# A change to a kernel

A Trainium2 kernel in raw Bass. Each change is traced through the code before it is run; then its result is given, and at the end why.

## The inputs

From the reference program:

~~~python
kernel_name = 'mk_prb_d1_jaxref_r4_5c1961'
~~~

The reference program's inputs, by name, type and shape:

~~~text
L0_attn_hidden_states: float32 [4, 1024, 256]
L0_attn_attn_norm_w: float32 [256]
L0_attn_Wq: float32 [256, 128]
L0_attn_Wk: float32 [256, 128]
L0_attn_Wv: float32 [256, 256]
L0_attn_Wg: float32 [256, 256]
L0_attn_Wgk1: float32 [256, 16]
L0_attn_Wgk2: float32 [16, 128]
L0_attn_bgk2: float32 [128]
L0_attn_gnorm_w: float32 [64]
L0_attn_Wo: float32 [256, 256]
L0_attn_mlp_norm_w: float32 [256]
L0_attn_W_gate: float32 [256, 704]
L0_attn_W_up: float32 [256, 704]
L0_attn_W_down: float32 [704, 256]
L0_ffn_norm_scale: float32 [256]
L0_ffn_w_router: float32 [8, 256]
L0_ffn_w_up: float32 [8, 1408, 256]
L0_ffn_w_down: float32 [8, 256, 704]
~~~

## The kernel

This version passes the check below. Parts that the changes do not touch are left out, as marked.

~~~python
from contextlib import ExitStack
import concourse.bass as bass
from concourse import mybir
ALU = mybir.AluOpType
ACT = mybir.ActivationFunctionType
AX = mybir.AxisListType.X
RMAX = bass.bass_isa.ReduceOp.max
F32 = mybir.dt.float32
F32R = mybir.dt.float32r
F16 = mybir.dt.float16
I32 = mybir.dt.int32
P = 128
U = 4
XS = 1024.0
WS = 8192.0
TINY = 1e-12
class Tile:
    def __init__(self, h, q):
        self.h, self.q = h, q
        self.i = h * U + q
    def back(self, k):
        d = (self.q - k) // U
        return Tile(self.h + d if d else self.h, (self.q - k) % U)
def wait(eng, sem, value):
    if isinstance(value, int) and value <= 0:
        return
    eng.wait_ge(sem, value)
def rep(ap, axis, n):
    a = ap.unsqueeze(axis)
    shape = list(a.shape)
    shape[axis] = n
    return a.to_broadcast(shape)
def program(nc, x, wqk, wvg, wgk1t, wgk2, bgk2, gnw, anw, mnw, fnw, wr, wo, wup, wdn, out):
    NTOK, D = x.shape
    NT = NTOK // P
    KD = D // P
    E = wr.shape[2]
    NH, TOPK, CH = 4, 2, 64
    DK, DV = wqk.shape[2] // 2, wvg.shape[2] // 2
    dk, dv = DK // NH, DV // NH
    QSCALE = float(dk) ** -0.5
    GSCALE = 1.0 / 16.0
    BT = 1024 // P
    R = E + 1
    NUP = wup.shape[3]
    HID = NUP // 2
    KH = (HID + P - 1) // P
    HT = HID - (KH - 1) * P
    MT = (NTOK * TOPK + E * (P - 1)) // P
    TT = NT + MT
    NSLOT = MT * P
    SL = [(0, 256), (256, 256), (512, HID - 512)]
    UPH, UPL, DNH, DNL = 0, KD * NUP, 2 * KD * NUP, 2 * KD * NUP + KH * D
    RW = DNL + KH * D
    ROW2 = NTOK + P
    assert KD == 2 and KH == 6 and NT == U * E and P == NH * dk and P == 2 * CH
    rows = nc.dram_tensor("rows", (ROW2 + NTOK, D), F32, kind="Internal").ap()
    meta = nc.dram_tensor("meta", (NSLOT, 2), I32, kind="Internal").ap()
    with ExitStack() as ctx:
        def sb(name, shape, dt=F32):
            return ctx.enter_context(nc.sbuf_tensor(name, shape, dt))
        made = {}
        def sem(name):
            if name not in made:
                made[name] = ctx.enter_context(nc.semaphore(name))
            return made[name]
        bank = [ctx.enter_context(nc.psum_tensor(f"bank{n}", [P, 512], F32)) for n in range(8)]
        ident = sb("ident", [P, P])
# ... lines 69 to 114 left out
        def over(name, shape, dt=F32):
            n = 4
            for s in shape[1:]:
                n *= s
            t = nc.alloc_sbuf_tensor_at(name, shape, dt, offset=place[0])
            place[0] += (n + 31) // 32 * 32
            assert place[0] <= wall0 + R * RW * 2
            return t
        CQ, CK, CV, CR, CO = DK, 2 * DK, 3 * DK, 3 * DK + 2 * DV, 3 * DK + 2 * DV + E
# ... lines 124 to 133 left out
        hmask = over("hmask", [P, NH])
        smask = over("smask", [P, P])
        keep = over("keep", [P, NT + 1])
        xin = over("xin", [P, U, D])
        xn = over("xn", [P, U, D])
        xs = over("xs", [P, U, D])
        st = over("st", [P, 6])
        mv = over("mv", [P, 2, 2])
        sd = over("sd", [P, 2, 2])
        ve = over("ve", [P, 2])
        half = over("half", [P, NH])
        xr = over("xr", [P, 2, D])
# ... lines 146 to 152 left out
        bs = over("bs", [P, P])
        eb = over("eb", [P, 2, P])
        enb = over("enb", [P, P])
# ... lines 156 to 161 left out
        gs = over("gs", [P, 2, DV])
        at = over("at", [P, NH, P])
        ken = over("ken", [P, 2, 2, P])
        tst = over("tst", [P, dv])
        fac = over("fac", [P, 1])
        sbd = over("sbd", [P, 2, NH, dv])
# ... lines 168 to 171 left out
        sig = over("sig", [P, DV])
# ... lines 173 to 175 left out
        oh_ = over("ogT_h", [P, 2, P], F32R)
        ol_ = over("ogT_l", [P, 2, P], F32R)
        x2 = over("x2", [P, 2, D])
        sq2 = over("sq2", [P, D])
        s2 = over("s2", [P, 2])
        r2 = over("r2", [P, 2])
        n_sb = over("n_sb", [P, 2, D])
# ... lines 183 to 211 left out
        NCST = 14 + 4 + NH + 8
        def part(r, first, n, p=P):
            return wall[0:p, bass.ds(r, 1), first:first + n].rearrange("p o n -> p (o n)")
        def up_ap(e, lo, k):
            return part(e, (UPH, UPL)[lo] + k * NUP, NUP)
        def dn_ap(e, lo):
            return part(e, (DNH, DNL)[lo], KH * D)
# ... lines 219 to 236 left out
        def phase1_done(eng):
            eng.wait_ge(sem("wo_done"), NT)
            eng.wait_ge(sem("n_ready"), NT)
            eng.wait_ge(sem("og1_ready"), NT)
            eng.wait_ge(sem("base_ready"), NT)
            for s in range(2):
                eng.wait_ge(sem(f"row_out{s}"), 16 * NT // 2)
                eng.wait_ge(sem(f"n_out{s}"), 16 * NT // 2)
                eng.wait_ge(sem(f"base_out{s}"), 16 * NT // 2)
        @block.sync
        def _(sp):
# ... lines 248 to 260 left out
            sp.wait_ge(sem("fill_ready"), 1)
            sp.dma_start(rows[NTOK:NTOK + P, :], zrow[:]).then_inc(sem("fill_out"), 16)
            def load(t):
                wait(sp, sem("xs_ready"), t.i - U + 1)
                wait(sp, sem("xr_ready"), t.i - U + 1)
                sp.dma_start(xin[:, t.q, :], x[bass.ds(t.i * P, P), :]).then_inc(sem(f"x_in{t.q}"), 16)
            def body(h, q, i):
                l = Tile(h, q)
                if i + 2 < NT:
                    load(l.back(-2))
                if i < NT:
                    sp.wait_ge(sem("xr_ready"), l.i + 1)
                    sp.dma_start(rows[bass.ds(l.i * P, P), :], xr[:, q % 2, :]).then_inc(sem(f"row_out{q % 2}"), 16)
                d = l.back(4)
                if 0 <= i - 4 < NT:
                    sp.wait_ge(sem("n_ready"), d.i + 1)
                    sp.dma_start(rows[bass.ds(d.i * P + ROW2, P), :], n_sb[:, d.q % 2, :]).then_inc(sem(f"n_out{d.q % 2}"), 16)
                    sp.wait_ge(sem("base_ready"), d.i + 1)
                    sp.dma_start(out[bass.ds(d.i * P, P), :], b_sb[:, d.q % 2, :]).then_inc(sem(f"base_out{d.q % 2}"), 16)
            def weights(e):
                sp.wait_ge(sem("up_lo"), 2 * e)
                sp.dma_start(stage_u[:], wup[bass.ds(e, 1), :, :, :].rearrange("o k p n -> p (o k) n")).then_inc(sem("stage_u_in"), 16)
                sp.wait_ge(sem("dn_lo"), e)
                sp.dma_start(stage_d[:, 0:KH - 1, :], wdn[bass.ds(e, 1), 0:(KH - 1) * P, :].rearrange("o (c p) n -> p (o c) n", p=P)).then_inc(sem("stage_d_in"), 16)
                sp.dma_start(stage_d[0:HT, KH - 1, :], wdn[bass.ds(e, 1), (KH - 1) * P:HID, :].rearrange("o p n -> (o p) n")).then_inc(sem("stage_d_in"), 16)
# ... lines 286 to 290 left out
                for q in range(U):
                    body(h, q, 2 * U + q)
            weights(1)
            for i in range(NT - U, NT + 4):
                body(i // U, i % U, i)
            with sp.Fori(2, R) as e:
                weights(e)
            for q in range(U):
                sp.wait_ge(sem(f"meta_out{q}"), 16 * NT * TOPK // U)
            sp.dma_start(meta_sb[:], meta.rearrange("(j p) c -> p j c", p=P)).then_inc(sem("meta_in"), 16)
        @block.gpsimd
        def _(pool):
# ... lines 303 to 346 left out
            def allreduce(col):
                g.partition_all_reduce(am[:, col:col + 1], pr[:, col:col + 1], P, RMAX).then_inc(sem("am_up" if col == 0 else "am_dn"), 1)
            def body(h, q, i):
                l = Tile(h, q)
                a, c, d = l.back(1), l.back(3), l.back(4)
                if 0 <= i - 3 < NT:
                    pool.wait_ge(sem("rh_ready"), c.i + 1)
                    wait(pool, sem("og1_ready"), c.i)
                    g.tensor_tensor(rhp[:], rh[:], half[:], ALU.pow).then_inc(sem("rhp_ready"), 1)
                if i < NT:
                    pool.wait_ge(sem("ve_ready"), 2 * l.i + 2)
                    wait(pool, sem("xr_ready"), l.i - 1)
                    g.tensor_tensor(sd[:, q % 2, :], ve[:], half[:, 0:2], ALU.pow).then_inc(sem("sd_ready"), 1)
                if 0 <= i - 4 < NT:
                    pool.wait_ge(sem("s2e_ready"), d.i + 1)
                    wait(pool, sem("n_ready"), d.i - 1)
                    g.tensor_tensor(r2[:, d.q % 2:d.q % 2 + 1], s2e[:, d.q % 2:d.q % 2 + 1], half[:, 0:1], ALU.pow).then_inc(sem("r2_ready"), 1)
                if 0 <= i - 3 < NT:
                    pool.wait_ge(sem("og1_ready"), c.i + 1)
                    wait(pool, sem("t2_done"), c.i - 1)
                    g.tensor_tensor(og[:, c.q % 2, :], og1[:], gs[:, c.q % 2, :], ALU.mult).then_inc(sem("og_ready"), 1)
                if 0 <= i - 4 < NT:
                    pool.wait_ge(sem("x2_ready"), d.i + 1)
                    wait(pool, sem(f"base_out{(d.q + 1) % 2}"), 8 * (d.i - 1 - (d.q + 1) % 2) + 16)
                    g.tensor_tensor(b_sb[:, d.q % 2, :], x2[:, d.q % 2, :], xs[:, d.q, :], ALU.add).then_inc(sem("base_ready"), 1)
                if i < NT:
                    pool.wait_ge(sem("xn_ready"), l.i + 1)
                    wait(pool, sem("base_ready"), l.i - U + 1)
                    g.tensor_tensor(xs[:, q, :], xin[:, q, :], xn[:, q, :], ALU.add).then_inc(sem("xs_ready"), 1)
                if 0 <= i - 1 < NT:
                    pool.wait_ge(sem("qe_ready"), a.i + 1)
                    wait(pool, sem("a_done"), a.i - 1)
                    g.tensor_tensor(qbd[:, a.q % 2, :, :], rep(qe[:, a.q % 2, :], 1, NH), rep(hmask[:], 2, P), ALU.mult).then_inc(sem("qbd_ready"), 1)
            for i in range(2 * U):
                body(i // U, i % U, i)
# ... lines 382 to 386 left out
            with pool.Fori(2, NT // U) as h:
                for q in range(U):
                    body(h, q, 2 * U + q)
            for i in range(NT, NT + 4):
                body(i // U, i % U, i)
            phase1_done(pool)
            pool.wait_ge(sem("fill_out"), 16)
            pool.wait_ge(sem("added"), 16)
            pool.wait_ge(sem("slots_ready"), 2)
            def step(h, q, i, e=None, more=True):
                t = Tile(h, q)
                x_, w = t.back(2), t.back(6)
                def scales():
                    g.tensor_copy(tabslot[:, x_.q, :], tab[:, bass.ds(x_.i, 1), :].rearrange("p o c -> p (o c)")).then_inc(sem("tab_ready"), 1)
# ... lines 401 to 445 left out
        def _(act):
# ... lines 447 to 451 left out
            def hi_up(e, k):
                act.wait_ge(sem("fu_ready"), e + 1)
                s.activation(up_ap(e, 0, k), stage_u[:, k, :], ACT.Copy, scale=fu[:, k:k + 1]).then_inc(sem("up_hi"), 1)
            def hi_dn(e):
                act.wait_ge(sem("fd_ready"), e + 1)
                s.activation(dn_ap(e, 0), stage_d[:].rearrange("p c n -> p (c n)"), ACT.Copy, scale=fd[:]).then_inc(sem("dn_hi"), 1)
            def body(h, q, i):
                l = Tile(h, q)
                a, b, c, d = l.back(1), l.back(2), l.back(3), l.back(4)
                A, B, C = 0 <= i - 1 < NT, 0 <= i - 2 < NT, 0 <= i - 3 < NT
                lp, ap, bp, cp, dp = q % 2, a.q % 2, b.q % 2, c.q % 2, d.q % 2
                if C:
                    act.wait_ge(sem("o_done"), c.i + 1)
                    wait(act, sem("ss_ready"), c.i)
                    s.activation(sq[:], bank[5][:, 0:DV], ACT.Square).then_inc(sem("sq_ready"), 1)
                if B:
                    act.wait_ge(sem("kt_done"), b.i + 1)
                    wait(act, sem("m_done"), b.i - 1)
                    s.activation(ken[0:CH, bp, 0, :], bank[4][0:CH, P:2 * P], ACT.Copy).then_inc(sem("ken_ready"), 1)
                    s.activation(ken[CH:P, bp, 1, :], bank[4][CH:P, P:2 * P], ACT.Copy).then_inc(sem("ken_ready"), 1)
                if 0 <= i - 4 < NT:
                    act.wait_ge(sem("x2_ready"), d.i + 1)
                    s.activation(sq2[:], x2[:, dp, :], ACT.Square, accum_out=s2[:, dp:dp + 1]).then_inc(sem("s2_ready"), 1)
                    act.wait_ge(sem("r2_ready"), d.i + 1)
                    wait(act, sem(f"n_out{1 - dp}"), 8 * (d.i - 1 - (1 - dp)) + 16)
                    s.activation(n_sb[:, dp, :], x2[:, dp, :], ACT.Copy, scale=r2[:, dp:dp + 1]).then_inc(sem("n_ready"), 1)
                if A:
                    act.wait_ge(sem("qk_done"), a.i + 1)
                    s.activation(au[:], bank[1][:, 0:P], ACT.Abs, bias=bgk[:]).then_inc(sem("au_ready"), 1)
                    act.wait_ge(sem("au_ready"), a.i + 1)
                    s.activation(e1[:], au[:], ACT.Exp, scale=-1.0).then_inc(sem("e1_ready"), 1)
                    act.wait_ge(sem("e1_ready"), a.i + 1)
                    wait(act, sem("gl_ready"), a.i)
                    s.activation(le[:], e1[:], ACT.Ln, bias=ones[:, 0:1]).then_inc(sem("le_ready"), 1)
                if i < NT:
                    act.wait_ge(sem("t1_done"), l.i + 1)
                    wait(act, sem("vg_done"), l.i - 1)
                    s.activation(xh[:, lp].rearrange("p k n -> p (k n)"), bank[0][:, 0:D], ACT.Copy).then_inc(sem("xh_ready"), 1)
                if A:
                    act.wait_ge(sem("bs_ready"), a.i + 1)
                    wait(act, sem("st_steps"), 5 * (a.i - 1))
                    s.activation(eb[:, ap, :], bs[:], ACT.Exp, scale=GSCALE).then_inc(sem("eb_ready"), 1)
                    wait(act, sem("ke_ready"), a.i)
                    s.activation(enb[:], bs[:], ACT.Exp, scale=-GSCALE).then_inc(sem("enb_ready"), 1)
                    act.wait_ge(sem("vg_done"), a.i + 1)
                    wait(act, sem("m_done"), a.i - 1)
                    wait(act, sem("o_done"), a.i - 1)
                    s.activation(v_sb[:, ap, :], bank[2][:, 0:DV], ACT.Copy).then_inc(sem("v_ready"), 1)
                if C:
                    act.wait_ge(sem("t2_done"), c.i + 1)
                    wait(act, sem("wo_done"), c.i)
                    s.activation(oh_[:].rearrange("p k n -> p (k n)"), bank[6][:, 0:D], ACT.Copy).then_inc(sem("oh_ready"), 1)
                if A:
                    wait(act, sem("lg_ready"), a.i)
                    s.activation(eg[:], bank[2][:, DV:2 * DV], ACT.Exp, scale=-1.0).then_inc(sem("eg_ready"), 1)
                    act.wait_ge(sem("eg_ready"), a.i + 1)
                    wait(act, sem("sig_ready"), a.i)
                    s.activation(gs1[:], eg[:], ACT.Ln, bias=ones[:, 0:1]).then_inc(sem("lg_ready"), 1)
                    act.wait_ge(sem("lg_ready"), a.i + 1)
                    wait(act, sem("gs_ready"), a.i)
                    s.activation(sig[:], gs1[:], ACT.Exp, scale=-1.0).then_inc(sem("sig_ready"), 1)
            for i in range(2 * U):
                body(i // U, i % U, i)
# ... lines 515 to 519 left out
            with act.Fori(2, NT // U) as h:
                for q in range(U):
                    body(h, q, 2 * U + q)
            for i in range(NT, NT + 4):
                body(i // U, i % U, i)
            act.wait_ge(sem("rt_ex"), 1)
            s.activation(ex[:].rearrange("p t e -> p (t e)"), sc2[:].rearrange("p t e -> p (t e)"), ACT.Exp).then_inc(sem("ex_ready"), 1)
            act.wait_ge(sem("rt_em2"), 1)
            s.activation(em2[:], m2[:], ACT.Exp).then_inc(sem("ex_ready"), 1)
            phase1_done(act)
            def step(h, q, i, e=None, more=True):
# ... lines 531 to 560 left out
        def _(dve):
# ... lines 562 to 578 left out
            def amax_up(e, n):
                dve.wait_ge(sem("stage_u_in"), (e + 1) * 16)
                v.tensor_reduce(pm[:], stage_u[:], AX, ALU.max, apply_absolute_value=True).then_inc(sem("pm_steps"), 1)
                dve.wait_ge(sem("pm_steps"), 2 * e + 1)
                v.tensor_tensor(pmn[:], pm[:], nabs[:, n, :], ALU.mult).then_inc(sem("pm_steps"), 1)
                dve.wait_ge(sem("pm_steps"), 2 * e + 2)
                v.tensor_reduce(pr[:, 0:1], pmn[:], AX, ALU.max).then_inc(sem("pr_up"), 1)
            def amax_dn(e):
                dve.wait_ge(sem("stage_d_in"), (e + 1) * 32)
                v.tensor_reduce(pr[:, 1:2], stage_d[:].rearrange("p c n -> p (c n)"), AX, ALU.max, apply_absolute_value=True).then_inc(sem("pr_dn"), 1)
            def scale_up(e, nw):
                n = sem("su_steps")
                dve.wait_ge(sem("am_up"), e + 1)
                v.tensor_scalar(amg[:, 0:1], am[:, 0:1], TINY, None, ALU.max).then_inc(n, 1)
                dve.wait_ge(n, 3 * e + 1)
                v.reciprocal(ia[:, 0:1], amg[:, 0:1]).then_inc(n, 1)
                v.tensor_scalar(ext[:, 0, bass.ds(e, 1)], amg[:, 0:1], 1.0 / (WS * XS), None, ALU.mult).then_inc(n, 1)
                dve.wait_ge(n, 3 * e + 3)
                v.tensor_scalar(fu[:], nw[:], ia[:, 0:1], WS, ALU.mult, ALU.mult).then_inc(sem("fu_ready"), 1)
                v.tensor_scalar(ext[:, 1, bass.ds(e, 1)], ia[:, 0:1], 0.5 / (WS * XS), None, ALU.mult).then_inc(sem("kap_ready"), 1)
            def scale_dn(e):
                n = sem("sd_steps")
                dve.wait_ge(sem("am_dn"), e + 1)
                v.tensor_scalar(amg[:, 1:2], am[:, 1:2], TINY, None, ALU.max).then_inc(n, 1)
                dve.wait_ge(n, 4 * e + 1)
                v.reciprocal(ia[:, 1:2], amg[:, 1:2]).then_inc(n, 1)
                v.tensor_tensor(am2[:], amg[:, 0:1], amg[:, 0:1], ALU.mult).then_inc(n, 1)
                dve.wait_ge(n, 4 * e + 3)
                v.tensor_scalar(fd[:], ia[:, 1:2], WS, None, ALU.mult).then_inc(sem("fd_ready"), 1)
                v.tensor_scalar(ext[:, 2, bass.ds(e, 1)], am2[:], amg[:, 1:2], 2.0 / WS, ALU.mult, ALU.mult).then_inc(n, 1)
            def lo_up(e, k):
                dve.wait_ge(sem("up_hi"), 2 * e + k + 1)
                v.scalar_tensor_tensor(up_ap(e, 1, k), stage_u[:, k, :], fu[:, k:k + 1], up_ap(e, 0, k), ALU.mult, ALU.subtract).then_inc(sem("up_lo"), 1)
            def lo_dn(e):
                dve.wait_ge(sem("dn_hi"), e + 1)
                v.scalar_tensor_tensor(dn_ap(e, 1), stage_d[:].rearrange("p c n -> p (c n)"), fd[:], dn_ap(e, 0), ALU.mult, ALU.subtract).then_inc(sem("dn_lo"), 1)
            def body(h, q, i):
                l = Tile(h, q)
                a, b, c, d = l.back(1), l.back(2), l.back(3), l.back(4)
                A, B, C = 0 <= i - 1 < NT, 0 <= i - 2 < NT, 0 <= i - 3 < NT
                lp, ap, bp, cp, dp = q % 2, a.q % 2, b.q % 2, c.q % 2, d.q % 2
                if i < NT:
                    n = sem("ln_steps")
                    dve.wait_ge(sem(f"x_in{q}"), 16 * h + 16)
                    v.bn_stats(st[:], xin[:, q, :]).then_inc(n, 1)
                    dve.wait_ge(n, 2 * l.i + 1)
                if C:
                    dve.wait_ge(sem("sq_ready"), c.i + 1)
                    v.tensor_reduce(ss[:], sq[:].rearrange("p (h e) -> p h e", h=NH), AX, ALU.add).then_inc(sem("ss_ready"), 1)
                if i < NT:
                    v.bn_aggr(mv[:, lp, :], st[:]).then_inc(n, 1)
                if C:
                    dve.wait_ge(sem("ss_ready"), c.i + 1)
                    wait(dve, sem("rhp_ready"), c.i)
                    v.tensor_scalar(rh[:], ss[:], 1.0 / dv, 1e-6, ALU.mult, ALU.add).then_inc(sem("rh_ready"), 1)
                if i < NT:
                    dve.wait_ge(n, 2 * l.i + 2)
                    wait(dve, sem("sd_ready"), l.i)
                    v.tensor_scalar(ve[:, 0:1], mv[:, lp, 1:2], 1e-5, None, ALU.add).then_inc(sem("ve_ready"), 1)
                    v.tensor_scalar(ve[:, 1:2], mv[:, lp, 1:2], 1.0 + 1e-6, 1e-11, ALU.mult, ALU.add).then_inc(sem("ve_ready"), 1)
                if 0 <= i - 4 < NT:
                    dve.wait_ge(sem("wo_done"), d.i + 1)
                    wait(dve, sem("n_ready"), d.i - 1)
                    wait(dve, sem("base_ready"), d.i - 1)
                    v.tensor_tensor(x2[:, dp, :], bank[7][:, 0:D], xn[:, d.q, :], ALU.add).then_inc(sem("x2_ready"), 1)
                if B:
                    dve.wait_ge(sem("a_done"), b.i + 1)
                    wait(dve, sem("o_done"), b.i)
                    v.tensor_tensor(at[:], bank[3][:].rearrange("p (h n) -> p h n", h=NH), rep(cmask[:], 1, NH), ALU.mult).then_inc(sem("at_ready"), 1)
                if C:
                    dve.wait_ge(sem("rhp_ready"), c.i + 1)
                    wait(dve, sem("og_ready"), c.i)
                    v.tensor_tensor(og1[:].rearrange("p (h e) -> p h e", h=NH), bank[5][:, 0:DV].rearrange("p (h e) -> p h e", h=NH),
                                    rep(rhp[:], 2, dv), ALU.mult).then_inc(sem("og1_ready"), 1)
                if 0 <= i - 4 < NT:
                    dve.wait_ge(sem("s2_ready"), d.i + 1)
                    wait(dve, sem("r2_ready"), d.i - 1)
                    v.tensor_scalar(s2e[:, dp:dp + 1], s2[:, dp:dp + 1], 1.0 / D, 1e-6, ALU.mult, ALU.add).then_inc(sem("s2e_ready"), 1)
                if i < NT:
                    dve.wait_ge(sem("sd_ready"), l.i + 1)
                    wait(dve, sem("t1_done"), l.i - 1)
                    wait(dve, sem(f"row_out{lp}"), 8 * (l.i - lp))
                    v.tensor_scalar(xr[:, lp, :], xin[:, q, :], mv[:, lp, 0:1], sd[:, lp, 1:2], ALU.subtract, ALU.mult).then_inc(sem("xr_ready"), 1)
                    wait(dve, sem("x2_ready"), l.i - U + 1)
                    wait(dve, sem("xs_ready"), l.i - U + 1)
                    v.tensor_scalar(xn[:, q, :], xin[:, q, :], mv[:, lp, 0:1], sd[:, lp, 0:1], ALU.subtract, ALU.mult).then_inc(sem("xn_ready"), 1)
                if B:
                    n = sem("st_steps")
                    wait(dve, sem("o_done"), b.i)
                    wait(dve, n, 5 * b.i)
                    v.scalar_tensor_tensor(sbd[:, 0], rep(tst[:], 1, NH), fac[:], rep(hmask[:], 2, dv), ALU.mult, ALU.mult).then_inc(n, 1)
                if A:
                    dve.wait_ge(sem("qk_done"), a.i + 1)
                    dve.wait_ge(sem("au_ready"), a.i + 1)
                    v.tensor_scalar(mu[:], bank[1][:, 0:P], bgk[:], 0.0, ALU.add, ALU.min).then_inc(sem("mu_ready"), 1)
                    v.tensor_copy(scores[:, bass.ds(a.i, 1), :].rearrange("p o e -> p (o e)"), bank[1][:, 3 * P:3 * P + E]).then_inc(sem("sc_ready"), 1)
                if B:
                    dve.wait_ge(sem("m_done"), b.i + 1)
                    dve.wait_ge(n, 5 * b.i + 1)
                    v.scalar_tensor_tensor(tst[:], tst[:], fac[:], bank[4][:, 0:dv], ALU.mult, ALU.add).then_inc(n, 1)
                if A:
                    dve.wait_ge(sem("le_ready"), a.i + 1)
                    dve.wait_ge(sem("mu_ready"), a.i + 1)
                    v.tensor_tensor(gl[:], mu[:], le[:], ALU.subtract).then_inc(sem("gl_ready"), 1)
                if B:
                    dve.wait_ge(n, 5 * b.i + 2)
                    v.scalar_tensor_tensor(sbd[:, 1], rep(tst[:], 1, NH), eb[:, bp, CH - 1:CH], rep(hmask[:], 2, dv), ALU.mult, ALU.mult).then_inc(n, 1)
                if A:
                    dve.wait_ge(sem("gl_ready"), a.i + 1)
                    wait(dve, sem("enb_ready"), a.i)
                    v.tensor_tensor_scan(bs[:], smask[:], gl[:], 0.0, ALU.mult, ALU.add).then_inc(sem("bs_ready"), 1)
                if B:
                    dve.wait_ge(n, 5 * b.i + 3)
                    v.scalar_tensor_tensor(tst[:], tst[:], eb[:, bp, CH - 1:CH], bank[4][:, dv:2 * dv], ALU.mult, ALU.add).then_inc(n, 1)
                    v.tensor_tensor(fac[:], eb[:, bp, P - 1:P], keep[:, bass.ds(b.i + 1, 1)], ALU.mult).then_inc(n, 1)
                if i < NT:
                    dve.wait_ge(sem("xh_ready"), l.i + 1)
                    v.tensor_tensor(xl[:, lp].rearrange("p k n -> p (k n)"), bank[0][:, 0:D],
                                    xh[:, lp].rearrange("p k n -> p (k n)").bitcast(F32), ALU.subtract).then_inc(sem("xl_ready"), 1)
                if A:
                    dve.wait_ge(sem("eb_ready"), a.i + 1)
                    wait(dve, sem("qbd_ready"), a.i - 1)
                    wait(dve, sem("o_done"), a.i - 1)
                    v.scalar_tensor_tensor(qe[:, ap, :], bank[1][:, P:2 * P], QSCALE, eb[:, ap, :], ALU.mult, ALU.mult).then_inc(sem("qe_ready"), 1)
                    dve.wait_ge(sem("enb_ready"), a.i + 1)
                    wait(dve, sem("kt_done"), a.i - 1)
                    v.tensor_tensor(ke[:, ap, :], bank[1][:, 2 * P:3 * P], enb[:], ALU.mult).then_inc(sem("ke_ready"), 1)
                if C:
                    dve.wait_ge(sem("oh_ready"), c.i + 1)
                    v.tensor_tensor(ol_[:].rearrange("p k n -> p (k n)"), bank[6][:, 0:D],
                                    oh_[:].rearrange("p k n -> p (k n)").bitcast(F32), ALU.subtract).then_inc(sem("ol_ready"), 1)
                if A:
                    dve.wait_ge(sem("sig_ready"), a.i + 1)
                    wait(dve, sem("og_ready"), a.i - 1)
                    v.tensor_tensor(gs[:, ap, :], bank[2][:, DV:2 * DV], sig[:], ALU.mult).then_inc(sem("gs_ready"), 1)
            for i in range(2 * U):
                body(i // U, i % U, i)
                if i == 0:
# ... lines 717 to 726 left out
            with dve.Fori(2, NT // U) as h:
                for q in range(U):
                    body(h, q, 2 * U + q)
            for i in range(NT, NT + 4):
                body(i // U, i % U, i)
            rs = [0]
            def link(ins):
                rs[0] += 1
                ins.then_inc(sem("rt_steps"), 1)
                dve.wait_ge(sem("rt_steps"), rs[0])
            flat = lambda t: t[:].rearrange("p t e -> p (t e)")
            dve.wait_ge(sem("sc_ready"), NT)
            def pick(src, m, oh):
                link(v.tensor_reduce(m[:], src[:], AX, ALU.max))
                link(v.tensor_tensor(eqm[:], src[:], rep(m[:], 2, E), ALU.is_equal))
                link(v.scalar_tensor_tensor(key[:], eqm[:], float(-E), rep(iota_e8[:], 1, NT), ALU.mult, ALU.add))
                link(v.tensor_reduce(ix[:], key[:], AX, ALU.min))
                link(v.tensor_tensor(oh[:], rep(ix[:], 2, E), rep(iota_e[:], 1, NT), ALU.is_equal))
# ... lines 745 to 837 left out
        def _(pe):
            m = nc.tensor
            def three(outp, hi, lo, whi, wlo, first, last):
                m.matmul(outp, hi, whi, start=first, stop=False, skip_group_check=True)
                m.matmul(outp, hi, wlo, start=False, stop=False, skip_group_check=True)
                return m.matmul(outp, lo, whi, start=False, stop=last, skip_group_check=True)
# ... lines 844 to 846 left out
            pe.wait_ge(sem("cst"), NCST)
            pe.wait_ge(sem("w1_lo"), KD)
            def body(h, q, i):
                l = Tile(h, q)
                a, b, c = l.back(1), l.back(2), l.back(3)
                A, B, C = 0 <= i - 1 < NT, 0 <= i - 2 < NT, 0 <= i - 3 < NT
                ap, bp, cp = a.q % 2, b.q % 2, c.q % 2
                if B:
                    pe.wait_ge(sem("ke_ready"), b.i + 1)
                    wait(pe, sem("st_steps"), 5 * b.i)
                    m.transpose(bank[4][:, P:2 * P], ke[:, bp, :], ident[:]).then_inc(sem("kt_done"), 1)
                    pe.wait_ge(sem("qbd_ready"), b.i + 1)
                    wait(pe, sem("at_ready"), b.i)
# ... lines 860 to 862 left out
                    wait(pe, sem("ke_ready"), a.i)
# ... lines 864 to 871 left out
                if B:
                    pe.wait_ge(sem("ken_ready"), 2 * b.i + 2)
                    pe.wait_ge(sem("v_ready"), b.i + 1)
                    for c_ in range(2):
                        for n in range(NH):
                            ins = m.matmul(bank[4][n * dk:(n + 1) * dk, c_ * dv:(c_ + 1) * dv], ken[:, bp, c_, n * dk:(n + 1) * dk],
                                           v_sb[:, bp, n * dv:(n + 1) * dv], start=True, stop=True)
                    ins.then_inc(sem("m_done"), 1)
                if i < NT:
                    pe.wait_ge(sem("xr_ready"), l.i + 1)
                    wait(pe, sem("xl_ready"), l.i)
                    for k in range(KD):
                        ins = m.transpose(bank[0][:, k * P:(k + 1) * P], xr[:, q % 2, k * P:(k + 1) * P], ident[:])
                    ins.then_inc(sem("t1_done"), 1)
                if A:
                    wait(pe, sem("v_ready"), a.i)
                    wait(pe, sem("gs_ready"), a.i)
                    for k in range(KD):
                        ins = three(bank[2][:], xh[:, ap, k, :], xl[:, ap, k, :], w1h[:, k, CV:CR], w1l[:, k, CV:CR], k == 0, k == KD - 1)
                    ins.then_inc(sem("vg_done"), 1)
                if C:
                    pe.wait_ge(sem("og_ready"), c.i + 1)
                    wait(pe, sem("ol_ready"), c.i)
# ... lines 895 to 898 left out
                    pe.wait_ge(sem("st_steps"), 5 * b.i + 3)
# ... lines 900 to 909 left out
                    pe.wait_ge(sem("ol_ready"), c.i + 1)
                    wait(pe, sem("x2_ready"), c.i)
# ... lines 912 to 916 left out
            with pe.Fori(2, NT // U) as h:
                for q in range(U):
                    body(h, q, 2 * U + q)
            for i in range(NT, NT + 4):
                body(i // U, i % U, i)
            phase1_done(pe)
            pe.wait_ge(sem("rt_ex"), 1)
# ... lines 924 to 969 left out
def kernel(**inputs):
# ... lines 971 to 975 left out
    B, T, D = x.shape
    chunks = lambda w: np.ascontiguousarray(w.reshape(D // P, P, w.shape[-1]))
    column = lambda w: np.ascontiguousarray(w.reshape(-1, P).T)
    H = a["attn_W_gate"].shape[1]
# ... lines 980 to 999 left out
    args = [nc.dram_tensor(f"in_{k}", v.shape, mybir.dt.from_np(v.dtype), kind="ExternalInput").ap() for k, v in arrays.items()]
    args.append(nc.dram_tensor("out_x", (B * T, D), F32, kind="ExternalOutput").ap())
# ... lines 1002 to 1005 left out
~~~

## The check

Each version is built for the chip and then run in the instruction-level simulator with its race detector on. The run must end, and the outputs must be finite and agree with the reference within bounds. A version can fail by a data race, a semaphore race, a deadlock, NaN or inf, wrong values, a read of memory that it has not written, or a refusal by the build. The simulator fills memory that was never written with NaN and refuses most reads of bytes that still belong to an earlier tile. The race detector takes semaphore waits and drains, with what follows from them, as order. Queue order serves between TensorE's matmuls and transposes, except in the row-tile case below; on another engine it does not order a compute instruction's write after an earlier compute instruction's read, whatever the distance. It also counts as data races, when nothing orders them, two engines on one PSUM bank and 32-partition quadrant, reads included; two matmuls from different row tiles of one tiling mode into one bank and quadrant; and two Pool instructions in which different Q7 cores both read or both write the same 16 partitions, the cores being counted from each operand's start partition. A wait on an engine's compute instruction covers its earlier compute instructions. Most reads of SBUF or PSUM bytes last written under another tensor's name are refused, padding included.

## Change 1, to the kernel above

~~~diff
--- before.py
+++ after.py
@@ -265,14 +265,15 @@
                 wait(sp, sem("xr_ready"), t.i - U + 1)
                 sp.dma_start(xin[:, t.q, :], x[bass.ds(t.i * P, P), :]).then_inc(sem(f"x_in{t.q}"), 16)
             def body(h, q, i):
-                l = Tile(h, q)
+                t = Tile(h, q)
+                l = t.back(1)
                 if i + 2 < NT:
-                    load(l.back(-2))
-                if i < NT:
+                    load(t.back(-2))
+                if 0 <= i - 1 < NT:
                     sp.wait_ge(sem("xr_ready"), l.i + 1)
-                    sp.dma_start(rows[bass.ds(l.i * P, P), :], xr[:, q % 2, :]).then_inc(sem(f"row_out{q % 2}"), 16)
+                    sp.dma_start(rows[bass.ds(l.i * P, P), :], xr[:, l.q % 2, :]).then_inc(sem(f"row_out{l.q % 2}"), 16)
                 d = l.back(4)
-                if 0 <= i - 4 < NT:
+                if 0 <= i - 5 < NT:
                     sp.wait_ge(sem("n_ready"), d.i + 1)
                     sp.dma_start(rows[bass.ds(d.i * P + ROW2, P), :], n_sb[:, d.q % 2, :]).then_inc(sem(f"n_out{d.q % 2}"), 16)
                     sp.wait_ge(sem("base_ready"), d.i + 1)
@@ -291,7 +292,7 @@
                 for q in range(U):
                     body(h, q, 2 * U + q)
             weights(1)
-            for i in range(NT - U, NT + 4):
+            for i in range(NT - U, NT + 5):
                 body(i // U, i % U, i)
             with sp.Fori(2, R) as e:
                 weights(e)
@@ -347,33 +348,35 @@
             def allreduce(col):
                 g.partition_all_reduce(am[:, col:col + 1], pr[:, col:col + 1], P, RMAX).then_inc(sem("am_up" if col == 0 else "am_dn"), 1)
             def body(h, q, i):
-                l = Tile(h, q)
+                t = Tile(h, q)
+                S = i < NT
+                l = t.back(1)
                 a, c, d = l.back(1), l.back(3), l.back(4)
-                if 0 <= i - 3 < NT:
+                if 0 <= i - 4 < NT:
                     pool.wait_ge(sem("rh_ready"), c.i + 1)
                     wait(pool, sem("og1_ready"), c.i)
                     g.tensor_tensor(rhp[:], rh[:], half[:], ALU.pow).then_inc(sem("rhp_ready"), 1)
-                if i < NT:
-                    pool.wait_ge(sem("ve_ready"), 2 * l.i + 2)
-                    wait(pool, sem("xr_ready"), l.i - 1)
-                    g.tensor_tensor(sd[:, q % 2, :], ve[:], half[:, 0:2], ALU.pow).then_inc(sem("sd_ready"), 1)
-                if 0 <= i - 4 < NT:
+                if 0 <= i - 5 < NT:
                     pool.wait_ge(sem("s2e_ready"), d.i + 1)
                     wait(pool, sem("n_ready"), d.i - 1)
                     g.tensor_tensor(r2[:, d.q % 2:d.q % 2 + 1], s2e[:, d.q % 2:d.q % 2 + 1], half[:, 0:1], ALU.pow).then_inc(sem("r2_ready"), 1)
-                if 0 <= i - 3 < NT:
+                if 0 <= i - 4 < NT:
                     pool.wait_ge(sem("og1_ready"), c.i + 1)
                     wait(pool, sem("t2_done"), c.i - 1)
                     g.tensor_tensor(og[:, c.q % 2, :], og1[:], gs[:, c.q % 2, :], ALU.mult).then_inc(sem("og_ready"), 1)
-                if 0 <= i - 4 < NT:
+                if 0 <= i - 5 < NT:
                     pool.wait_ge(sem("x2_ready"), d.i + 1)
                     wait(pool, sem(f"base_out{(d.q + 1) % 2}"), 8 * (d.i - 1 - (d.q + 1) % 2) + 16)
                     g.tensor_tensor(b_sb[:, d.q % 2, :], x2[:, d.q % 2, :], xs[:, d.q, :], ALU.add).then_inc(sem("base_ready"), 1)
-                if i < NT:
+                if S:
+                    pool.wait_ge(sem("ve_ready"), 2 * t.i + 2)
+                    wait(pool, sem("xr_ready"), t.i - 1)
+                    g.tensor_tensor(sd[:, q % 2, :], ve[:], half[:, 0:2], ALU.pow).then_inc(sem("sd_ready"), 1)
+                if 0 <= i - 1 < NT:
                     pool.wait_ge(sem("xn_ready"), l.i + 1)
                     wait(pool, sem("base_ready"), l.i - U + 1)
-                    g.tensor_tensor(xs[:, q, :], xin[:, q, :], xn[:, q, :], ALU.add).then_inc(sem("xs_ready"), 1)
-                if 0 <= i - 1 < NT:
+                    g.tensor_tensor(xs[:, l.q, :], xin[:, l.q, :], xn[:, l.q, :], ALU.add).then_inc(sem("xs_ready"), 1)
+                if 0 <= i - 2 < NT:
                     pool.wait_ge(sem("qe_ready"), a.i + 1)
                     wait(pool, sem("a_done"), a.i - 1)
                     g.tensor_tensor(qbd[:, a.q % 2, :, :], rep(qe[:, a.q % 2, :], 1, NH), rep(hmask[:], 2, P), ALU.mult).then_inc(sem("qbd_ready"), 1)
@@ -387,7 +390,7 @@
             with pool.Fori(2, NT // U) as h:
                 for q in range(U):
                     body(h, q, 2 * U + q)
-            for i in range(NT, NT + 4):
+            for i in range(NT, NT + 5):
                 body(i // U, i % U, i)
             phase1_done(pool)
             pool.wait_ge(sem("fill_out"), 16)
@@ -456,10 +459,11 @@
                 act.wait_ge(sem("fd_ready"), e + 1)
                 s.activation(dn_ap(e, 0), stage_d[:].rearrange("p c n -> p (c n)"), ACT.Copy, scale=fd[:]).then_inc(sem("dn_hi"), 1)
             def body(h, q, i):
-                l = Tile(h, q)
+                t = Tile(h, q)
+                l = t.back(1)
                 a, b, c, d = l.back(1), l.back(2), l.back(3), l.back(4)
-                A, B, C = 0 <= i - 1 < NT, 0 <= i - 2 < NT, 0 <= i - 3 < NT
-                lp, ap, bp, cp, dp = q % 2, a.q % 2, b.q % 2, c.q % 2, d.q % 2
+                A, B, C = 0 <= i - 2 < NT, 0 <= i - 3 < NT, 0 <= i - 4 < NT
+                lp, ap, bp, cp, dp = l.q % 2, a.q % 2, b.q % 2, c.q % 2, d.q % 2
                 if C:
                     act.wait_ge(sem("o_done"), c.i + 1)
                     wait(act, sem("ss_ready"), c.i)
@@ -469,12 +473,9 @@
                     wait(act, sem("m_done"), b.i - 1)
                     s.activation(ken[0:CH, bp, 0, :], bank[4][0:CH, P:2 * P], ACT.Copy).then_inc(sem("ken_ready"), 1)
                     s.activation(ken[CH:P, bp, 1, :], bank[4][CH:P, P:2 * P], ACT.Copy).then_inc(sem("ken_ready"), 1)
-                if 0 <= i - 4 < NT:
+                if 0 <= i - 5 < NT:
                     act.wait_ge(sem("x2_ready"), d.i + 1)
                     s.activation(sq2[:], x2[:, dp, :], ACT.Square, accum_out=s2[:, dp:dp + 1]).then_inc(sem("s2_ready"), 1)
-                    act.wait_ge(sem("r2_ready"), d.i + 1)
-                    wait(act, sem(f"n_out{1 - dp}"), 8 * (d.i - 1 - (1 - dp)) + 16)
-                    s.activation(n_sb[:, dp, :], x2[:, dp, :], ACT.Copy, scale=r2[:, dp:dp + 1]).then_inc(sem("n_ready"), 1)
                 if A:
                     act.wait_ge(sem("qk_done"), a.i + 1)
                     s.activation(au[:], bank[1][:, 0:P], ACT.Abs, bias=bgk[:]).then_inc(sem("au_ready"), 1)
@@ -483,16 +484,11 @@
                     act.wait_ge(sem("e1_ready"), a.i + 1)
                     wait(act, sem("gl_ready"), a.i)
                     s.activation(le[:], e1[:], ACT.Ln, bias=ones[:, 0:1]).then_inc(sem("le_ready"), 1)
-                if i < NT:
+                if 0 <= i - 1 < NT:
                     act.wait_ge(sem("t1_done"), l.i + 1)
                     wait(act, sem("vg_done"), l.i - 1)
                     s.activation(xh[:, lp].rearrange("p k n -> p (k n)"), bank[0][:, 0:D], ACT.Copy).then_inc(sem("xh_ready"), 1)
                 if A:
-                    act.wait_ge(sem("bs_ready"), a.i + 1)
-                    wait(act, sem("st_steps"), 5 * (a.i - 1))
-                    s.activation(eb[:, ap, :], bs[:], ACT.Exp, scale=GSCALE).then_inc(sem("eb_ready"), 1)
-                    wait(act, sem("ke_ready"), a.i)
-                    s.activation(enb[:], bs[:], ACT.Exp, scale=-GSCALE).then_inc(sem("enb_ready"), 1)
                     act.wait_ge(sem("vg_done"), a.i + 1)
                     wait(act, sem("m_done"), a.i - 1)
                     wait(act, sem("o_done"), a.i - 1)
@@ -502,11 +498,21 @@
                     wait(act, sem("wo_done"), c.i)
                     s.activation(oh_[:].rearrange("p k n -> p (k n)"), bank[6][:, 0:D], ACT.Copy).then_inc(sem("oh_ready"), 1)
                 if A:
+                    act.wait_ge(sem("bs_ready"), a.i + 1)
+                    wait(act, sem("st_steps"), 5 * (a.i - 1))
+                    s.activation(eb[:, ap, :], bs[:], ACT.Exp, scale=GSCALE).then_inc(sem("eb_ready"), 1)
+                    wait(act, sem("ke_ready"), a.i)
+                    s.activation(enb[:], bs[:], ACT.Exp, scale=-GSCALE).then_inc(sem("enb_ready"), 1)
                     wait(act, sem("lg_ready"), a.i)
                     s.activation(eg[:], bank[2][:, DV:2 * DV], ACT.Exp, scale=-1.0).then_inc(sem("eg_ready"), 1)
                     act.wait_ge(sem("eg_ready"), a.i + 1)
                     wait(act, sem("sig_ready"), a.i)
                     s.activation(gs1[:], eg[:], ACT.Ln, bias=ones[:, 0:1]).then_inc(sem("lg_ready"), 1)
+                if 0 <= i - 5 < NT:
+                    act.wait_ge(sem("r2_ready"), d.i + 1)
+                    wait(act, sem(f"n_out{1 - dp}"), 8 * (d.i - 1 - (1 - dp)) + 16)
+                    s.activation(n_sb[:, dp, :], x2[:, dp, :], ACT.Copy, scale=r2[:, dp:dp + 1]).then_inc(sem("n_ready"), 1)
+                if A:
                     act.wait_ge(sem("lg_ready"), a.i + 1)
                     wait(act, sem("gs_ready"), a.i)
                     s.activation(sig[:], gs1[:], ACT.Exp, scale=-1.0).then_inc(sem("sig_ready"), 1)
@@ -520,7 +526,7 @@
             with act.Fori(2, NT // U) as h:
                 for q in range(U):
                     body(h, q, 2 * U + q)
-            for i in range(NT, NT + 4):
+            for i in range(NT, NT + 5):
                 body(i // U, i % U, i)
             act.wait_ge(sem("rt_ex"), 1)
             s.activation(ex[:].rearrange("p t e -> p (t e)"), sc2[:].rearrange("p t e -> p (t e)"), ACT.Exp).then_inc(sem("ex_ready"), 1)
@@ -613,34 +619,36 @@
                 dve.wait_ge(sem("dn_hi"), e + 1)
                 v.scalar_tensor_tensor(dn_ap(e, 1), stage_d[:].rearrange("p c n -> p (c n)"), fd[:], dn_ap(e, 0), ALU.mult, ALU.subtract).then_inc(sem("dn_lo"), 1)
             def body(h, q, i):
-                l = Tile(h, q)
+                t = Tile(h, q)
+                S = i < NT
+                l = t.back(1)
                 a, b, c, d = l.back(1), l.back(2), l.back(3), l.back(4)
-                A, B, C = 0 <= i - 1 < NT, 0 <= i - 2 < NT, 0 <= i - 3 < NT
-                lp, ap, bp, cp, dp = q % 2, a.q % 2, b.q % 2, c.q % 2, d.q % 2
-                if i < NT:
-                    n = sem("ln_steps")
-                    dve.wait_ge(sem(f"x_in{q}"), 16 * h + 16)
-                    v.bn_stats(st[:], xin[:, q, :]).then_inc(n, 1)
-                    dve.wait_ge(n, 2 * l.i + 1)
+                A, B, C = 0 <= i - 2 < NT, 0 <= i - 3 < NT, 0 <= i - 4 < NT
+                lp, ap, bp, cp, dp = l.q % 2, a.q % 2, b.q % 2, c.q % 2, d.q % 2
                 if C:
                     dve.wait_ge(sem("sq_ready"), c.i + 1)
                     v.tensor_reduce(ss[:], sq[:].rearrange("p (h e) -> p h e", h=NH), AX, ALU.add).then_inc(sem("ss_ready"), 1)
-                if i < NT:
-                    v.bn_aggr(mv[:, lp, :], st[:]).then_inc(n, 1)
-                if C:
                     dve.wait_ge(sem("ss_ready"), c.i + 1)
                     wait(dve, sem("rhp_ready"), c.i)
                     v.tensor_scalar(rh[:], ss[:], 1.0 / dv, 1e-6, ALU.mult, ALU.add).then_inc(sem("rh_ready"), 1)
-                if i < NT:
-                    dve.wait_ge(n, 2 * l.i + 2)
-                    wait(dve, sem("sd_ready"), l.i)
-                    v.tensor_scalar(ve[:, 0:1], mv[:, lp, 1:2], 1e-5, None, ALU.add).then_inc(sem("ve_ready"), 1)
-                    v.tensor_scalar(ve[:, 1:2], mv[:, lp, 1:2], 1.0 + 1e-6, 1e-11, ALU.mult, ALU.add).then_inc(sem("ve_ready"), 1)
-                if 0 <= i - 4 < NT:
+                if 0 <= i - 1 < NT:
+                    dve.wait_ge(sem("sd_ready"), l.i + 1)
+                    wait(dve, sem("t1_done"), l.i - 1)
+                    wait(dve, sem(f"row_out{lp}"), 8 * (l.i - lp))
+                    v.tensor_scalar(xr[:, lp, :], xin[:, l.q, :], mv[:, lp, 0:1], sd[:, lp, 1:2], ALU.subtract, ALU.mult).then_inc(sem("xr_ready"), 1)
+                if 0 <= i - 5 < NT:
                     dve.wait_ge(sem("wo_done"), d.i + 1)
                     wait(dve, sem("n_ready"), d.i - 1)
                     wait(dve, sem("base_ready"), d.i - 1)
                     v.tensor_tensor(x2[:, dp, :], bank[7][:, 0:D], xn[:, d.q, :], ALU.add).then_inc(sem("x2_ready"), 1)
+                if 0 <= i - 1 < NT:
+                    wait(dve, sem("x2_ready"), l.i - U + 1)
+                    wait(dve, sem("xs_ready"), l.i - U + 1)
+                    v.tensor_scalar(xn[:, l.q, :], xin[:, l.q, :], mv[:, lp, 0:1], sd[:, lp, 0:1], ALU.subtract, ALU.mult).then_inc(sem("xn_ready"), 1)
+                if B:
+                    dve.wait_ge(sem("sig_ready"), b.i + 1)
+                    wait(dve, sem("og_ready"), b.i - 1)
+                    v.tensor_tensor(gs[:, bp, :], bank[2][:, DV:2 * DV], sig[:], ALU.mult).then_inc(sem("gs_ready"), 1)
                 if B:
                     dve.wait_ge(sem("a_done"), b.i + 1)
                     wait(dve, sem("o_done"), b.i)
@@ -650,51 +658,58 @@
                     wait(dve, sem("og_ready"), c.i)
                     v.tensor_tensor(og1[:].rearrange("p (h e) -> p h e", h=NH), bank[5][:, 0:DV].rearrange("p (h e) -> p h e", h=NH),
                                     rep(rhp[:], 2, dv), ALU.mult).then_inc(sem("og1_ready"), 1)
-                if 0 <= i - 4 < NT:
+                if 0 <= i - 5 < NT:
                     dve.wait_ge(sem("s2_ready"), d.i + 1)
                     wait(dve, sem("r2_ready"), d.i - 1)
                     v.tensor_scalar(s2e[:, dp:dp + 1], s2[:, dp:dp + 1], 1.0 / D, 1e-6, ALU.mult, ALU.add).then_inc(sem("s2e_ready"), 1)
-                if i < NT:
-                    dve.wait_ge(sem("sd_ready"), l.i + 1)
-                    wait(dve, sem("t1_done"), l.i - 1)
-                    wait(dve, sem(f"row_out{lp}"), 8 * (l.i - lp))
-                    v.tensor_scalar(xr[:, lp, :], xin[:, q, :], mv[:, lp, 0:1], sd[:, lp, 1:2], ALU.subtract, ALU.mult).then_inc(sem("xr_ready"), 1)
-                    wait(dve, sem("x2_ready"), l.i - U + 1)
-                    wait(dve, sem("xs_ready"), l.i - U + 1)
-                    v.tensor_scalar(xn[:, q, :], xin[:, q, :], mv[:, lp, 0:1], sd[:, lp, 0:1], ALU.subtract, ALU.mult).then_inc(sem("xn_ready"), 1)
+                if S:
+                    k = sem("ln_steps")
+                    dve.wait_ge(sem(f"x_in{q}"), 16 * h + 16)
+                    v.bn_stats(st[:], xin[:, q, :]).then_inc(k, 1)
+                    dve.wait_ge(k, 2 * t.i + 1)
                 if B:
                     n = sem("st_steps")
                     wait(dve, sem("o_done"), b.i)
                     wait(dve, n, 5 * b.i)
                     v.scalar_tensor_tensor(sbd[:, 0], rep(tst[:], 1, NH), fac[:], rep(hmask[:], 2, dv), ALU.mult, ALU.mult).then_inc(n, 1)
+                if S:
+                    v.bn_aggr(mv[:, q % 2, :], st[:]).then_inc(k, 1)
+                if B:
+                    dve.wait_ge(sem("m_done"), b.i + 1)
+                    dve.wait_ge(n, 5 * b.i + 1)
+                    v.scalar_tensor_tensor(tst[:], tst[:], fac[:], bank[4][:, 0:dv], ALU.mult, ALU.add).then_inc(n, 1)
+                if B:
+                    dve.wait_ge(n, 5 * b.i + 2)
+                    v.scalar_tensor_tensor(sbd[:, 1], rep(tst[:], 1, NH), eb[:, bp, CH - 1:CH], rep(hmask[:], 2, dv), ALU.mult, ALU.mult).then_inc(n, 1)
+                if S:
+                    dve.wait_ge(k, 2 * t.i + 2)
+                    wait(dve, sem("sd_ready"), t.i)
+                    v.tensor_scalar(ve[:, 0:1], mv[:, q % 2, 1:2], 1e-5, None, ALU.add).then_inc(sem("ve_ready"), 1)
+                    v.tensor_scalar(ve[:, 1:2], mv[:, q % 2, 1:2], 1.0 + 1e-6, 1e-11, ALU.mult, ALU.add).then_inc(sem("ve_ready"), 1)
                 if A:
                     dve.wait_ge(sem("qk_done"), a.i + 1)
                     dve.wait_ge(sem("au_ready"), a.i + 1)
                     v.tensor_scalar(mu[:], bank[1][:, 0:P], bgk[:], 0.0, ALU.add, ALU.min).then_inc(sem("mu_ready"), 1)
                     v.tensor_copy(scores[:, bass.ds(a.i, 1), :].rearrange("p o e -> p (o e)"), bank[1][:, 3 * P:3 * P + E]).then_inc(sem("sc_ready"), 1)
                 if B:
-                    dve.wait_ge(sem("m_done"), b.i + 1)
-                    dve.wait_ge(n, 5 * b.i + 1)
-                    v.scalar_tensor_tensor(tst[:], tst[:], fac[:], bank[4][:, 0:dv], ALU.mult, ALU.add).then_inc(n, 1)
+                    dve.wait_ge(n, 5 * b.i + 3)
+                    v.scalar_tensor_tensor(tst[:], tst[:], eb[:, bp, CH - 1:CH], bank[4][:, dv:2 * dv], ALU.mult, ALU.add).then_inc(n, 1)
+                    v.tensor_tensor(fac[:], eb[:, bp, P - 1:P], keep[:, bass.ds(b.i + 1, 1)], ALU.mult).then_inc(n, 1)
                 if A:
                     dve.wait_ge(sem("le_ready"), a.i + 1)
                     dve.wait_ge(sem("mu_ready"), a.i + 1)
                     v.tensor_tensor(gl[:], mu[:], le[:], ALU.subtract).then_inc(sem("gl_ready"), 1)
-                if B:
-                    dve.wait_ge(n, 5 * b.i + 2)
-                    v.scalar_tensor_tensor(sbd[:, 1], rep(tst[:], 1, NH), eb[:, bp, CH - 1:CH], rep(hmask[:], 2, dv), ALU.mult, ALU.mult).then_inc(n, 1)
-                if A:
                     dve.wait_ge(sem("gl_ready"), a.i + 1)
                     wait(dve, sem("enb_ready"), a.i)
                     v.tensor_tensor_scan(bs[:], smask[:], gl[:], 0.0, ALU.mult, ALU.add).then_inc(sem("bs_ready"), 1)
-                if B:
-                    dve.wait_ge(n, 5 * b.i + 3)
-                    v.scalar_tensor_tensor(tst[:], tst[:], eb[:, bp, CH - 1:CH], bank[4][:, dv:2 * dv], ALU.mult, ALU.add).then_inc(n, 1)
-                    v.tensor_tensor(fac[:], eb[:, bp, P - 1:P], keep[:, bass.ds(b.i + 1, 1)], ALU.mult).then_inc(n, 1)
-                if i < NT:
+                if 0 <= i - 1 < NT:
                     dve.wait_ge(sem("xh_ready"), l.i + 1)
                     v.tensor_tensor(xl[:, lp].rearrange("p k n -> p (k n)"), bank[0][:, 0:D],
                                     xh[:, lp].rearrange("p k n -> p (k n)").bitcast(F32), ALU.subtract).then_inc(sem("xl_ready"), 1)
+                if C:
+                    dve.wait_ge(sem("oh_ready"), c.i + 1)
+                    v.tensor_tensor(ol_[:].rearrange("p k n -> p (k n)"), bank[6][:, 0:D],
+                                    oh_[:].rearrange("p k n -> p (k n)").bitcast(F32), ALU.subtract).then_inc(sem("ol_ready"), 1)
                 if A:
                     dve.wait_ge(sem("eb_ready"), a.i + 1)
                     wait(dve, sem("qbd_ready"), a.i - 1)
@@ -703,14 +718,6 @@
                     dve.wait_ge(sem("enb_ready"), a.i + 1)
                     wait(dve, sem("kt_done"), a.i - 1)
                     v.tensor_tensor(ke[:, ap, :], bank[1][:, 2 * P:3 * P], enb[:], ALU.mult).then_inc(sem("ke_ready"), 1)
-                if C:
-                    dve.wait_ge(sem("oh_ready"), c.i + 1)
-                    v.tensor_tensor(ol_[:].rearrange("p k n -> p (k n)"), bank[6][:, 0:D],
-                                    oh_[:].rearrange("p k n -> p (k n)").bitcast(F32), ALU.subtract).then_inc(sem("ol_ready"), 1)
-                if A:
-                    dve.wait_ge(sem("sig_ready"), a.i + 1)
-                    wait(dve, sem("og_ready"), a.i - 1)
-                    v.tensor_tensor(gs[:, ap, :], bank[2][:, DV:2 * DV], sig[:], ALU.mult).then_inc(sem("gs_ready"), 1)
             for i in range(2 * U):
                 body(i // U, i % U, i)
                 if i == 0:
@@ -727,7 +734,7 @@
             with dve.Fori(2, NT // U) as h:
                 for q in range(U):
                     body(h, q, 2 * U + q)
-            for i in range(NT, NT + 4):
+            for i in range(NT, NT + 5):
                 body(i // U, i % U, i)
             rs = [0]
             def link(ins):
@@ -847,9 +854,10 @@
             pe.wait_ge(sem("cst"), NCST)
             pe.wait_ge(sem("w1_lo"), KD)
             def body(h, q, i):
-                l = Tile(h, q)
+                t = Tile(h, q)
+                l = t.back(1)
                 a, b, c = l.back(1), l.back(2), l.back(3)
-                A, B, C = 0 <= i - 1 < NT, 0 <= i - 2 < NT, 0 <= i - 3 < NT
+                A, B, C = 0 <= i - 2 < NT, 0 <= i - 3 < NT, 0 <= i - 4 < NT
                 ap, bp, cp = a.q % 2, b.q % 2, c.q % 2
                 if B:
                     pe.wait_ge(sem("ke_ready"), b.i + 1)
@@ -877,11 +885,11 @@
                             ins = m.matmul(bank[4][n * dk:(n + 1) * dk, c_ * dv:(c_ + 1) * dv], ken[:, bp, c_, n * dk:(n + 1) * dk],
                                            v_sb[:, bp, n * dv:(n + 1) * dv], start=True, stop=True)
                     ins.then_inc(sem("m_done"), 1)
-                if i < NT:
+                if 0 <= i - 1 < NT:
                     pe.wait_ge(sem("xr_ready"), l.i + 1)
                     wait(pe, sem("xl_ready"), l.i)
                     for k in range(KD):
-                        ins = m.transpose(bank[0][:, k * P:(k + 1) * P], xr[:, q % 2, k * P:(k + 1) * P], ident[:])
+                        ins = m.transpose(bank[0][:, k * P:(k + 1) * P], xr[:, l.q % 2, k * P:(k + 1) * P], ident[:])
                     ins.then_inc(sem("t1_done"), 1)
                 if A:
                     wait(pe, sem("v_ready"), a.i)
@@ -917,7 +925,7 @@
             with pe.Fori(2, NT // U) as h:
                 for q in range(U):
                     body(h, q, 2 * U + q)
-            for i in range(NT, NT + 4):
+            for i in range(NT, NT + 5):
                 body(i // U, i % U, i)
             phase1_done(pe)
             pe.wait_ge(sem("rt_ex"), 1)
~~~

### Trace

1. Hunks in order.
 - SP: `t = Tile(h, q)`, `l = t.back(1)`. Row, n and base DMAs move one trip later, loads stay on `t`, and the tail ends at NT + 5.
 - Pool: `sd` stays on tile t and moves behind `b_sb`. `rhp, r2, og, b_sb, xs, qbd` shift one trip.
 - ACT: all stages shift. `n_sb` moves between `gs1` and `sig`; `eb`/`enb` move behind `v_sb` and `oh_`.
 - DVE: `bn_stats, bn_aggr, ve` stay on t and spread out. `xr`, `x2`, `xn` move to the front. `gs` moves from the A stage to B of the next trip. `ol_` moves before `qe`/`ke`.
 - PE: shift only; `xr[:, l.q % 2]`. Tails of Pool, ACT, DVE and PE go to NT + 5.

2. Indices. At trip i: l=i-1, a=i-2, b=i-3, c=i-4, d=i-5, and every guard moved by the same one. At i=0 only `S` is true. The first loop trip h=2, q=0, i=8 gives l=Tile(h-1,3)=7 and d=Tile(h-2,3)=3, so no symbolic wait goes negative: `8 * (d.i - 1 - (1 - dp)) + 16` = 8*2+16 = 32. The last trip i=NT+4 gives d=NT-1. All NT tiles are served, as `phase1_done` needs.

3. SP and `xin` (4 slots). Trip i loads tile i+2 over tile i-2, with `xs_ready` and `xr_ready` >= i-1, so tile i-2 has finished both. `xs(i-2)` runs on Pool in trip i-1 after `xn_ready`, so `xn` is covered, and `bn_stats` precedes these on DVE. Does the load arrive? `bn_stats(i+1)` needs the load issued in SP trip i-1, which rests on `xs(i-3)` from Pool trip i-2. No cycle.

4. `st`, `mv`, `ve`, `sd`. `bn_aggr(t)` writes `mv[:, q % 2]`, last read by `xn(t-2)` in trip i-1. Does anything order that write on DVE itself? `dve.wait_ge(k, 2 * t.i + 1)` waits on `bn_stats(t)`, which is later than that `xn`, and so covers it. `st` is freed by the previous trip's `2 * t.i + 2` wait. `ve` is rewritten after `sd_ready >= t.i`. Pool rewrites `sd[q % 2]` after `xr_ready >= t.i - 1`; `xn(t-2)` also reads it, but it is older than `ve(t)`, which Pool awaits. `xr(l)` reads after `sd_ready >= l.i + 1`. `k` and `n` are separate names, each bound before use under its guard.

5. `xn` and `xs`. `xn(l)` waits `x2_ready >= l.i - 3`, which includes x2 of tile l-4 = d, in the same trip. x2(d) is written just above it, so the wait can be met. `xs(l)` waits `base_ready >= l.i - 3`, again d, and `b_sb(d)` stands earlier in Pool's body. `b_sb(d)` reading `xs(d)`: x2(d) follows wo(d), which follows the PE's use of `qbd(d)`, later on Pool than `xs(d)`. That holds in the tail too, where no loads help.

6. The moved `gs`. It now runs in trip i for b=i-3.
 - PSUM bank 2 is read by ACT (`v_sb`, `eg`) and DVE, so two-engine reads are at stake. `gs(b)` waits `sig_ready >= b.i + 1`, after both ACT reads of tile b. PE writes tile a only after `gs_ready >= a.i`, which is gs(b), and ACT's next reads wait for `vg_done >= a.i + 1`. No overlap.
 - `sig` is rewritten after `gs_ready >= a.i`.
 - Pool's `og(c)` has no `gs_ready` wait. It waits `og1_ready >= c.i + 1`; og1(c) is in trip i, while gs(c) was in trip i-1 on the same engine, so it is covered.
 - `gs[bp]` over tile b-2: `og_ready >= b.i - 1` includes b-2, from Pool trip i-1.

7. State chain. The increments per tile remain sbd0, tst, sbd1, tst, fac. With b=0: waits 1, 2, 3, then 5 in total; PE's `5 * b.i + 3` still means sbd1. `fac` is written after the wait at +3, hence after its reader at step 2. `eb(b)` was awaited by `qe(b)` in trip i-1. Bank 4: ACT reads ken before m, since PE waits `ken_ready`; DVE reads after `m_done`; the next transpose waits `st_steps >= 5 * b.i`. Ordered.

8. `mu`, `gl`, `bs`. `gl(a)` overwrites what the scan of a-1 read in the previous trip. Own waits such as `dve.wait_ge(k, 2 * t.i + 1)` cover it; in the tail `dve.wait_ge(n, 5 * b.i + 1)` does. `bs` is rewritten after `enb_ready >= a.i`. Bank 1: ACT's Abs comes first, DVE after `au_ready`, then PE after `ke_ready`.

9. ACT's moves. `n_sb(d)` waits `r2_ready >= d.i + 1`; x2 is rewritten only after `n_ready >= d.i - 1` of the later tile. The `n_out{1 - dp}` wait names tile d-1, while the slot was read by the DMA of d-2. The Trainium skill's DMA page says a later descriptor's completion means an earlier one in that engine's queue has finished reading; both DMAs are 128-partition copies on one queue over all 16 engines, so the read is over. `s2[dp]` is rewritten after x2(d), later on DVE than s2e(d-2). `eg` and `gs1` keep their `lg_ready` and `sig_ready` waits, and `eg` still follows the `vg_done` wait.

10. Deadlock, trip i.
 - DVE's front (ss, rh, xr, x2, xn, gs) needs trip i-1 results, plus ACT's sq, itself needing o(c) of PE trip i-1, and Pool's sd(t-1).
 - PE: kt(b) and a_done(b) use ke and qbd of i-1; ken comes from ACT; then m, t1 (xr done), vg (gs done).
 - Pool: rhp, then r2 (s2e stands after og1 on DVE; sq2 precedes on ACT), og, b_sb, then sd after `ve`. ve lies before DVE's wait for le.
 - ACT: au, le, xh (t1), v (vg), oh (t2 from og), then eb (bs). DVE does bs, xl (xh), ol (oh), then qe (eb): ACT issues oh before eb and DVE's bs precedes ol, so neither closes a loop.
 - `n_sb` needs r2 and SP's n DMA of tile d-1 from trip i-1; `sig` needs gs(b). SP's n(d) follows. Nothing waits on a later trip.

11. Remaining buffers. `xr[lp]`: `t1_done >= l.i - 1` and `row_out{lp}` of `8 * (l.i - lp)`; for l=3 that is 16, the DMA of tile 1. `xh`/`xl`: `vg_done >= l.i - 1`. `oh_`/`ol_`: `wo_done >= c.i`, and bank 6 by `ol_ready`. Bank 0: t1(l) waits `xl_ready >= l.i`. Bank 3: at(b) reads after `a_done`, and PE waits `at_ready`. No tensor is added, no operand form changes and GpSimd gets no PSUM operand.

12. Partly left out: the weight interludes of Pool, ACT and DVE in the first trips, and PE's lines around qk, o and wo. The diff leaves them alone; each body still needs nothing beyond its own trip number on other engines, so an interlude after body i gains no forward dependence.

13. Weighing: no fault followed to an end. The riskiest new access is `gs(b)` on bank 2 in the next trip, closed by `sig_ready >= b.i + 1` on one side and PE's `gs_ready >= a.i` on the other. Next is `mv` under `bn_aggr`, closed by the `ln_steps` wait. The forecast is a pass, with the unseen interludes the main doubt.

Verdict before the run: it passes the check (chance of passing: 86 in 100).

### Result

The version passed the check.

## Why change 1 passed

A near version deadlocked:

~~~text
DeadlockException: Deadlock detected!
simulate(): machine quiescent with 24 timeline(s) still parked — deadlock:
  core 0 I-184: parked on SemWait { wait: SyncWait { sync_type: semaphore, id: 113, ant_name: Some("n_ready"), wait_mode: sem_ge_imm, wait_value: Some(1), wait_reg: None }, receive_overhead_ns: 0 }
  core 0 I-1943: parked on SemWait { wait: SyncWait { sync_type: semaphore, id: 146, ant_name: Some("x2_ready"), wait_mode: sem_ge_imm, wait_value: Some(1), wait_reg: None }, receive_overhead_ns: 8 }
[cut]
~~~

From that version to this one:

~~~diff
--- before.py
+++ after.py
@@ -637,7 +637,4 @@
                     wait(dve, sem(f"row_out{lp}"), 8 * (l.i - lp))
                     v.tensor_scalar(xr[:, lp, :], xin[:, l.q, :], mv[:, lp, 0:1], sd[:, lp, 1:2], ALU.subtract, ALU.mult).then_inc(sem("xr_ready"), 1)
-                    wait(dve, sem("x2_ready"), l.i - U + 1)
-                    wait(dve, sem("xs_ready"), l.i - U + 1)
-                    v.tensor_scalar(xn[:, l.q, :], xin[:, l.q, :], mv[:, lp, 0:1], sd[:, lp, 0:1], ALU.subtract, ALU.mult).then_inc(sem("xn_ready"), 1)
                 if 0 <= i - 5 < NT:
                     dve.wait_ge(sem("wo_done"), d.i + 1)
@@ -645,4 +642,8 @@
                     wait(dve, sem("base_ready"), d.i - 1)
                     v.tensor_tensor(x2[:, dp, :], bank[7][:, 0:D], xn[:, d.q, :], ALU.add).then_inc(sem("x2_ready"), 1)
+                if 0 <= i - 1 < NT:
+                    wait(dve, sem("x2_ready"), l.i - U + 1)
+                    wait(dve, sem("xs_ready"), l.i - U + 1)
+                    v.tensor_scalar(xn[:, l.q, :], xin[:, l.q, :], mv[:, lp, 0:1], sd[:, lp, 0:1], ALU.subtract, ALU.mult).then_inc(sem("xn_ready"), 1)
                 if B:
                     dve.wait_ge(sem("sig_ready"), b.i + 1)
~~~

The easiest place to break is DVE trip i=5. There l is tile 4 and d is tile 0, because d = l.back(4). Before `xn` overwrites slot 0, the body waits `wait(dve, sem("x2_ready"), l.i - U + 1)`, that is `x2_ready` >= 1. Only x2 of tile 0 gives that first increment, and after the shift DVE issues it in the same trip. DVE takes its stream in order, so x2(d) must stand above the wait. Its guard `0 <= i - 5 < NT` is first true at this trip, and x2(0) rests on `wo_done`, not on `xn(4)`. The other wait, `xs_ready` >= 1, is met by Pool's `xs(0)` from trip 1.

The near version put the wait and `xn` above x2. DVE then waits for an increment standing behind its own wait. The message shows a wait on `x2_ready` with value 1, which fits, and one on `n_ready` with value 1, likely downstream, since `n_sb` of tile 0 needs x2(0). The message names no engine, so which parked instruction is DVE's is likely, not stated. The differing lines move only that block below x2.

The deciding rule is in-order issue together with the code's counts, and the message agrees. A chip run is not run.

The trace in hindsight. The forecast was right. Step 5 decided it: it put x2 of tile l-4 in the same trip as `xn(l)` and saw it "written just above it". The near run confirms that order matters. Step 5's chain from wo(d) back to `qbd(d)`, and parts of steps 10 and 11 on qk, o and wo, rest on PE lines partly left out. Step 12's view of the weight interludes rests on left-out lines as well. The pass settles those doubts for the simulated run. It does not settle step 9's reliance on DMA read order on a chip.

To carry over. When a software pipeline is shifted and its stages reordered, check for each slot-reuse wait whether the increment it needs comes from the same engine in the same trip; if so, that producer must be issued above the wait.
